# A change to a kernel

A Trainium2 kernel in raw Bass. Each change is traced through the code before it is run; then its result is given, and at the end why.

## The inputs

The reference program's inputs, by name, type and shape:

~~~text
x: float32 [8, 128, 256]
ctx_2048: float32 [8, 128, 256]
g_xattn: float32 [1]
g_ffn: float32 [1]
L0_xattn_time_decay: float32 [256]
L0_xattn_time_first: float32 [256]
L0_ffn_gate_w: float32 [16, 256]
L0_ffn_w_gate_up: float32 [16, 256, 352]
L0_ffn_w_down: float32 [16, 176, 256]
L0_ffn_shared_gate_up: float32 [256, 704]
L0_ffn_shared_down: float32 [352, 256]
~~~

## The kernel

This version passes the check below. Parts that the changes do not touch are left out, as marked.

~~~python
from contextlib import ExitStack
import concourse.bass as bass
from concourse import mybir
ALU = mybir.AluOpType
ACT = mybir.ActivationFunctionType
AX = mybir.AxisListType
F32 = mybir.dt.float32
F16 = mybir.dt.float16
BF16 = mybir.dt.bfloat16
U32 = mybir.dt.uint32
I32 = mybir.dt.int32
P = 128
EPS = 1e-5
NEG = -1e38
def gated_wkv_moe(nc, x, ctx_in, g_xattn, g_ffn, decay, first, gate_w, w_gate_up, w_down, s_gate_up, s_down, out):
    NB, T, D = x.shape
    NE, _, J2 = w_gate_up.shape
    J = J2 // 2
    S2 = s_gate_up.shape[1]
    SJ = S2 // 2
    NTOK = NB * T
    DC = D // P
    JH = J // 2
    PAIRS = 2 * NTOK
    NT = PAIRS // P + NE - 1
    NTP = 32
    SEQ = 2 * DC
    TP = T + 1
    NCH = NB // 2
    SCH = [(k * P, min(P, SJ - k * P)) for k in range((SJ + P - 1) // P)]
    assert T == P and DC == 2 and NT < NTP and JH <= P and PAIRS <= 2048
    xn_rows = nc.dram_tensor("xn_rows", (NTOK, D), F32, kind="Internal").ap()
    y_rows = nc.dram_tensor("y_rows", (PAIRS + NT * P, D), F32, kind="Internal").ap()
    with ExitStack() as ctx:
        def sb(name, shape, dt=F32):
            return ctx.enter_context(nc.sbuf_tensor(name, shape, dt))
        def psum(name, shape, dt=F32):
            return ctx.enter_context(nc.psum_tensor(name, shape, dt))
        def sem(name):
            return ctx.enter_context(nc.semaphore(name))
# ... lines 41 to 51 left out
        yw, e2v, num, den, diff = wk[:, 0:2], wk[:, 2], wk[:, 3], wk[:, 4], wk[:, 5:7]
        y2 = xg[:, 0:2 * NB, :].rearrange("p (b k) d -> p b k d", k=2)
        xn = sb("xn", [P, 4, D])
        stats = sb("stats", [P, NB, 6])
# ... lines 56 to 59 left out
        first_act = sb("first_act", [P, 1])
        kv = sb("kv", [P, NCH, 2, SEQ, TP])
        pp = sb("pp", [P, 2, SEQ, TP])
        ex = sb("ex", [P, 2, 4, SEQ, TP])
        vb = sb("vb", [P, SEQ, TP])
        aa = sb("aa", [P, SEQ, TP])
        bb = sb("bb", [P, SEQ, TP])
        decay_t = sb("decay_t", [P, SEQ, TP])
        cols = sb("cols", [P, 2, DC])
        wcol = sb("wcol", [P, DC])
        neg_cols = sb("neg_cols", [P, 2, DC])
        shift = sb("shift", [P, 2, NB])
        gates = sb("gates", [P, 2])
# ... lines 73 to 88 left out
        row_f = sb("row_f", [P, 2 * NB])
        free = ex[:].rearrange("p a k s t -> p (a k s t)")
        hot_words, tile_words = 2 * NB * P // 2, 2 * NB * NTP // 2
        row_hot = free[:, 0:hot_words].bitcast(F16).rearrange("p (q r) -> p q r", r=P)
# ... lines 93 to 126 left out
        bank_x = psum("bank_x", [P, 512])
        bank_l = psum("bank_l", [P, 512])
        bank_g = psum("bank_g", [P, 2, 512])
        bank_h = psum("bank_h", [P, 512])
        x_in = [sem(f"x_in{c}") for c in range(NCH)]
        v_in = [sem(f"v_in{c}") for c in range(NCH)]
        cols_in = sem("cols_in")
        gates_in = sem("gates_in")
        router_in = sem("router_in")
        shared_in = sem("shared_in")
        experts_in = sem("experts_in")
        xn_stored = [sem(f"xn_stored{q}") for q in range(4)]
        rows_gathered = [sem(f"rows_gathered{q}") for q in range(4)]
        rows_scattered = [sem(f"rows_scattered{q}") for q in range(2)]
        y_back = [sem(f"y_back{b}") for b in range(NB)]
        out_stored = sem("out_stored")
        dve_step = sem("dve_step")
        pool_step = sem("pool_step")
        consts_ready = sem("consts_ready")
        half_ready = sem("half_ready")
        table_loaded = sem("table_loaded")
        gates_ready = sem("gates_ready")
        w_ready = sem("w_ready")
        decay_ready = sem("decay_ready")
        var_ready = sem("var_ready")
        rstd_ready = sem("rstd_ready")
        kn_ready = sem("kn_ready")
        in_turned = sem("in_turned")
        kv_ready = sem("kv_ready")
        shift_ready = sem("shift_ready")
        xn_shift_ready = sem("xn_shift_ready")
        max_ready = sem("max_ready")
        diff_ready = sem("diff_ready")
        relu_done = sem("relu_done")
        dve_relu_done = sem("dve_relu_done")
        exps_ready = sem("exps_ready")
        vb_ready = sem("vb_ready")
        aa_ready = sem("aa_ready")
        num_ready = sem("num_ready")
        yw_ready = sem("yw_ready")
        yw_turned = sem("yw_turned")
        x1_ready = sem("x1_ready")
        xn_ready = sem("xn_ready")
        xn_turned = sem("xn_turned")
        xnT_ready = sem("xnT_ready")
        gate_turned = sem("gate_turned")
        gate_ready = sem("gate_ready")
        logits_ready = sem("logits_ready")
        lg_ready = sem("lg_ready")
        sgu_ready = sem("sgu_ready")
        sth_ready = sem("sth_ready")
        hs_ready = sem("hs_ready")
# ... lines 179 to 205 left out
        xn_dram = xn_rows.rearrange("(b t) d -> t b d", t=P)
        y_dram = y_rows[0:PAIRS, :].rearrange("(k b t) d -> t b k d", t=P, k=2)
        wgu_dram = w_gate_up.rearrange("e (c p) j -> p e c j", p=P)
        wdn_dram = w_down.rearrange("e (c p) d -> p e c d", p=JH)
# ... lines 210 to 217 left out
        def _(sp):
            for c in range(NCH):
                sp.dma_start(x1[:, 2 * c:2 * c + 2, :], x_dram[:, 2 * c:2 * c + 2, :]).then_inc(x_in[c], 16)
            for c in range(1, NCH):
                sp.dma_start(v_rows[:, 2 * c:2 * c + 2, :], v_dram[:, 2 * c:2 * c + 2, :]).then_inc(v_in[c], 16)
            sp.dma_start(gates[:, 0:1], g_xattn.rearrange("(a b) -> a b", a=1).to_broadcast([P, 1])).then_inc(gates_in, 16)
            sp.dma_start(gates[:, 1:2], g_ffn.rearrange("(a b) -> a b", a=1).to_broadcast([P, 1])).then_inc(gates_in, 16)
            sp.dma_start(gate_rows[:], gate_w).then_inc(router_in, 16)
            sp.dma_start(s_gu[:], s_gate_up.rearrange("(c p) j -> p c j", p=P)).then_inc(shared_in, 16)
            for k, (at, n) in enumerate(SCH):
                sp.dma_start(s_dn[0:n, k, :], s_down[at:at + n, :]).then_inc(shared_in, 16)
            for q in range(4):
                sp.dma_start(w_gu[:, 4 * q:4 * q + 4], wgu_dram[:, 4 * q:4 * q + 4]).then_inc(experts_in, 16)
                sp.dma_start(w_dn[:, 4 * q:4 * q + 4], wdn_dram[:, 4 * q:4 * q + 4]).then_inc(experts_in, 16)
            for b in range(NB):
                sp.wait_ge(xn_ready, b + 1)
                sp.dma_start(xn_dram[:, b, :], xn[:, b % 4, :]).then_inc(xn_stored[b % 4], 16)
            sp.wait_ge(rows_scattered[0], 16 * ((NT + 1) // 2))
            sp.wait_ge(rows_scattered[1], 16 * (NT // 2))
            sp.wait_ge(xg_turned, NT)
            for b in range(NB):
                sp.dma_start(y2[:, b], y_dram[:, b]).then_inc(y_back[b], 16)
            for b in range(NB):
                sp.wait_ge(out_ready, b + 1)
                sp.dma_start(out_dram[:, b, :], x1[:, b, :]).then_inc(out_stored, 16)
            sp.wait_ge(out_stored, 16 * NB)
        @block.gpsimd
        def _(pool):
            steps = [0]
            def do(ins):
                steps[0] += 1
                ins.then_inc(pool_step, 1)
            def settle():
                pool.wait_ge(pool_step, steps[0])
            do(pool.memset(ident[:], 0.0))
            do(pool.memset(tri[:], 1.0))
            settle()
            pool.affine_select(out=ident[:], in_=ident[:], compare_op=ALU.not_equal, fill=1.0, base=0,
# ... lines 256 to 258 left out
            def rsqrt(which, c):
                pool.wait_ge(var_ready, NCH * which + c + 1)
                pair = slice(2 * c, 2 * c + 2)
                pool.tensor_tensor(rstd[:, which, pair], vpe[:, pair], neg_half[:, pair],
                                   ALU.pow).then_inc(rstd_ready, 1)
            for c in range(NCH):
                rsqrt(0, c)
            pool.affine_select(out=tri[:], in_=tri[:], compare_op=ALU.is_gt, fill=0.0, base=0,
                               pattern=[[1, P]], channel_multiplier=-1).then_inc(consts_ready, 1)
            pool.memset(ones[:], 1.0).then_inc(consts_ready, 1)
            pool.memset(ones_f[:], 1.0).then_inc(consts_ready, 1)
            pool.memset(both[:, NB, :], 0.0).then_inc(consts_ready, 1)
            kw = dict(allow_small_or_imprecise_dtypes=True)
            pool.iota(iota_e[:], pattern=[[1, NE]], base=0, channel_multiplier=0, **kw).then_inc(consts_ready, 1)
            pool.iota(iota_t[:], pattern=[[1, NTP]], base=0, channel_multiplier=0, **kw).then_inc(consts_ready, 1)
            pool.iota(iota_r[:], pattern=[[1, P]], base=0, channel_multiplier=0, **kw).then_inc(consts_ready, 1)
            pool.iota(pair_no[:], pattern=[[NTOK, 2], [P, NB]], base=1, channel_multiplier=1, **kw).then_inc(consts_ready, 1)
            pool.iota(pad_row[:], pattern=[[P, NTP]], base=PAIRS + 1, channel_multiplier=1, **kw).then_inc(consts_ready, 1)
            def pool_difference(c):
                pool.wait_ge(max_ready, c + 1)
                if c >= 2:
                    pool.wait_ge(exps_ready, c - 1)
                pool.tensor_tensor(diff[:, c % 2], pp[:, c % 2, :, 0:T], kv[:, c, 0, :, 1:TP],
                                   ALU.subtract).then_inc(diff_ready, 1)
            for c in range(NCH):
                e1, _, e2, e2b = (ex[:, c % 2, k, :, 1:TP] for k in range(4))
                v = kv[:, c, 1, :, 1:TP]
                pool.wait_ge(exps_ready, c + 1)
                if c >= 1:
                    pool.wait_ge(aa_ready, c)
                pool.tensor_tensor(vb[:, :, 1:TP], e2b, v, ALU.mult).then_inc(vb_ready, 1)
                do(pool.tensor_tensor(e2v, e2, v, ALU.mult))
                if c == 0:
                    pool_difference(1)
                pool.wait_ge(aa_ready, c + 1)
                if c >= 1:
                    pool.wait_ge(yw_ready, c)
                do(pool.tensor_tensor(num, e1, aa[:, :, 0:T], ALU.mult))
                settle()
                pool.tensor_tensor(num, num, e2v, ALU.add).then_inc(num_ready, 1)
                if c + 2 < NCH:
                    pool_difference(c + 2)
                rsqrt(1, c)
            pool.wait_ge(tile_hot_ready, 1)
            pool.tensor_tensor(tile_val, tile_hot, pair_no[:].unsqueeze(2).to_broadcast([P, 2 * NB, NTP]),
                               ALU.mult).then_inc(tile_val_ready, 1)
            def gather(i):
                pool.indirect_dma_start(xg[:, i % 4, :], None, xn_rows,
                                        bass.IndirectOffsetOnAxis(token_u[:, i:i + 1], 0)).then_inc(rows_gathered[i % 4], 16)
            def scatter(i):
                pool.wait_ge(yt_ready, i + 1)
                pool.indirect_dma_start(y_rows, bass.IndirectOffsetOnAxis(pair_u[:, i:i + 1], 0),
                                        yt[:, i % 2, :], None).then_inc(rows_scattered[i % 2], 16)
# ... lines 312 to 314 left out
            AHEAD = 4
# ... lines 316 to 324 left out
        def _(act):
            with nc.allow_non_contiguous_dma(reason="two columns of 128 words"):
                act.dma_start(cols[:, 0, :], decay.rearrange("(c p) -> p c", p=P)).then_inc(cols_in, 16)
                act.dma_start(cols[:, 1, :], first.rearrange("(c p) -> p c", p=P)).then_inc(cols_in, 16)
            act.dma_start(v_rows[:, 0:2, :], v_dram[:, 0:2, :]).then_inc(v_in[0], 16)
            act.wait_ge(half_ready, 1)
            act.activation(first_act[:], neg_half[:, 0:1], ACT.Tanh).then_inc(table_loaded, 1)
            def exp_decay():
                act.wait_ge(cols_in, 32)
                act.activation(wcol[:], cols[:, 0, :], ACT.Exp).then_inc(w_ready, 1)
            def tanh_gates():
                act.wait_ge(gates_in, 32)
                act.activation(tg[:], gates[:], ACT.Tanh).then_inc(gates_ready, 1)
            def norm_in(b):
                act.wait_ge(shift_ready, b // 2 + 1)
                act.activation(kn[:, b, :], x1[:, b, :], ACT.Identity, bias=shift[:, 0, b:b + 1],
                               scale=rstd[:, 0, b:b + 1]).then_inc(kn_ready, 1)
            def move_kv(b):
                c = b // 2
                act.wait_ge(in_turned, b + 1)
                act.activation(kv[:, c, :, DC * (b % 2):DC * (b % 2) + DC, 1:TP],
                               bank_in[:, b % 2, :].rearrange("p (k s t) -> p k s t", k=2, s=DC),
                               ACT.Copy).then_inc(kv_ready, 1)
            def exps_in_parts(c):
                act.wait_ge(diff_ready, c + 1)
                if c == 0:
                    act.wait_ge(decay_ready, 3)
                if c >= 2:
                    act.wait_ge(yw_ready, c - 1)
                    act.wait_ge(num_ready, c - 1)
                e = ex[:, c % 2]
                for k in range(DC):
                    a = diff[:, c % 2, k:SEQ:DC, :]
                    w, u, neg_w, neg_u = wcol[:, k:k + 1], cols[:, 1, k:k + 1], neg_cols[:, 0, k:k + 1], neg_cols[:, 1, k:k + 1]
                    for kind, (scale, bias) in enumerate(((-1.0, u), (-1.0, neg_w), (1.0, neg_u), (1.0, w))):
                        if c == 0 and kind >= 2:
                            continue
                        act.activation(e[:, kind, k:SEQ:DC, 1:TP], a, ACT.Relu, bias=bias,
                                       scale=scale).then_inc(relu_done, 1)
                    if k == 0:
                        yield
                yield
                act.wait_ge(relu_done, 4 * DC * (c + 1) - 2 * DC)
                if c == 0:
                    act.wait_ge(dve_relu_done, 2 * DC)
                flat = e[:, :, :, 1:TP].rearrange("p k s t -> p (k s) t")
                act.activation(flat, flat, ACT.Exp, scale=-1.0).then_inc(exps_ready, 1)
            def exps(c):
                for _ in exps_in_parts(c):
                    pass
            def norm_xn(b):
                act.wait_ge(xn_shift_ready, b // 2 + 1)
                if b >= 4:
                    act.wait_ge(xn_stored[b % 4], 16 * (b // 4))
                    act.wait_ge(xn_turned, b // 2 - 1)
                act.activation(xn[:, b % 4, :], x1[:, b, :], ACT.Identity, bias=shift[:, 1, b:b + 1],
                               scale=rstd[:, 1, b:b + 1]).then_inc(xn_ready, 1)
            def move_xnT(c):
                act.wait_ge(xn_turned, c + 1)
                act.activation(xnT[:, 2 * c:2 * c + 2], bank_x[:].rearrange("p (b c t) -> p b c t", b=2, c=DC),
                               ACT.Copy).then_inc(xnT_ready, 1)
            def move_logits(c):
                act.wait_ge(logits_ready, c + 1)
                act.activation(lg[:, 2 * c:2 * c + 2, :],
                               bank_l[:, 2 * c * NE:(2 * c + 2) * NE].rearrange("p (b e) -> p b e", e=NE),
                               ACT.Copy).then_inc(lg_ready, 1)
            def shared_tanh(b):
                act.wait_ge(sgu_ready, b + 1)
                if b >= 2:
                    act.wait_ge(hs_ready, b - 1)
                act.activation(th[:, b % 2], sg_banks[b % 2][:, 0, 0:SJ], ACT.Tanh, scale=0.5).then_inc(sth_ready, 1)
            def move_hsT(b):
                act.wait_ge(hs_turned, b + 1)
                if b >= 2:
                    act.wait_ge(sy_ready, b - 1)
                full = SJ // P
                act.activation(hsT[:, b % 2, 0:full, :], bank_h[:, 0:full * P].rearrange("p (k t) -> p k t", t=P),
                               ACT.Copy).then_inc(hsT_ready, 1)
                rest = SCH[full][1]
                act.activation(hsT[0:rest, b % 2, full, :], bank_h[0:rest, full * P:(full + 1) * P],
                               ACT.Copy).then_inc(hsT_ready, 1)
            def move_gate():
                act.wait_ge(gate_turned, 1)
                act.activation(gate_t[:], bank_h[:, 0:DC * NE].rearrange("p (c e) -> p c e", c=DC),
                               ACT.Copy).then_inc(gate_ready, 1)
# ... lines 410 to 430 left out
            for c in range(1, NCH + 1):
                ahead = exps_in_parts(c + 1) if c + 1 < NCH else iter(())
                if c < NCH:
                    norm_xn(2 * c - 2)
# ... lines 435 to 457 left out
            move_hsT(NB - 1)
            def silu(i, par):
                act.wait_ge(gu_ready, i + 1)
                act.activation(sg[:, par, :], gu_bank[par][:, 0:J], ACT.Silu).then_inc(sg_ready, 1)
            def move_y(i, par, reused):
                act.wait_ge(y_ready, i + 1)
                if reused is not None:
                    act.wait_ge(rows_scattered[par], reused)
                act.activation(yt[:, par, :], yo_bank[par][:, 0:D], ACT.Copy).then_inc(yt_ready, 1)
            for i in range(4):
                silu(i, i % 2)
# ... lines 469 to 477 left out
            act.wait_ge(esub_ready, 2)
            act.activation(esub, esub, ACT.Exp).then_inc(eexp_ready, 1)
            act.activation(etop[:], etop[:], ACT.Exp).then_inc(eexp_ready, 1)
        @block.tensor
        def _(pe):
            pe.wait_ge(consts_ready, 1)
            def turn_in(b):
                c = b // 2
                pe.wait_ge(kn_ready, b + 1)
                pe.wait_ge(v_in[c], 16)
                if b >= 2:
                    pe.wait_ge(kv_ready, b - 1)
                for s, rows in enumerate((kn, v_rows)):
                    for k in range(DC):
                        at = (s * DC + k) * P
                        mm = pe.transpose(bank_in[:, b % 2, at:at + P], rows[:, b, k * P:(k + 1) * P], ident[:])
                mm.then_inc(in_turned, 1)
            def turn_yw(c):
                pe.wait_ge(yw_ready, c + 1)
                if c >= 2:
                    pe.wait_ge(sy_added, 2 * c - 3)
                for s in range(SEQ):
                    mm = pe.transpose(bank_y[:, s * P:(s + 1) * P], yw[:, c % 2, s, :], ident[:])
                mm.then_inc(yw_turned, 1)
            def turn_xn(c):
                pe.wait_ge(xn_ready, 2 * c + 2)
                if c >= 2:
                    pe.wait_ge(sy_added, 2 * c - 2)
                for n in range(2):
                    for k in range(DC):
                        at = (DC * n + k) * P
                        mm = pe.transpose(bank_x[:, at:at + P], xn[:, (2 * c + n) % 4, k * P:(k + 1) * P], ident[:])
                mm.then_inc(xn_turned, 1)
            def logits(c):
                pe.wait_ge(xnT_ready, c + 1)
                if c == 0:
                    pe.wait_ge(gate_ready, 1)
                else:
                    pe.wait_ge(lg_ready, c)
                for b in (2 * c, 2 * c + 1):
                    for k in range(DC):
                        mm = pe.matmul(bank_l[:, b * NE:(b + 1) * NE], xnT[:, b, k, :], gate_t[:, k, :],
                                       start=(k == 0), stop=(k == DC - 1))
                mm.then_inc(logits_ready, 1)
            def shared_up(b):
                if b == 0:
                    pe.wait_ge(shared_in, 16 * (1 + len(SCH)))
                if b == 1:
                    pe.wait_ge(kv_ready, NB)
                if b >= 2:
                    pe.wait_ge(hs_ready, b - 1)
                for n in range(2):
                    for k in range(DC):
                        mm = pe.matmul(sg_banks[b % 2][:, n, 0:SJ], xnT[:, b, k, :], s_gu[:, k, n * SJ:(n + 1) * SJ],
                                       start=(k == 0), stop=(k == DC - 1))
                mm.then_inc(sgu_ready, 1)
            def turn_hs(b):
                pe.wait_ge(hs_ready, b + 1)
                if b >= 1:
                    pe.wait_ge(hsT_ready, 2 * b)
                for k, (at, n) in enumerate(SCH):
                    mm = pe.transpose(bank_h[0:n, k * P:(k + 1) * P], hs[:, b % 2, at:at + n], ident[:])
                mm.then_inc(hs_turned, 1)
            def shared_down(b):
                pe.wait_ge(hsT_ready, 2 * b + 2)
                if b % 2 == 0 and b < NB - 2:
                    pe.wait_ge(x1_ready, b // 2 + 2)
                elif b % 2 == 1:
                    pe.wait_ge(xnT_ready, min(b // 2 + 2, NCH))
                if b >= 2:
                    pe.wait_ge(sy_added, b - 1)
                for k, (at, n) in enumerate(SCH):
                    mm = pe.matmul(sy_bank[b % 2][:, 0:D], hsT[0:n, b % 2, k, :], s_dn[0:n, k, :],
                                   start=(k == 0), stop=(k == len(SCH) - 1))
                mm.then_inc(sy_ready, 1)
# ... lines 553 to 560 left out
            for c in range(NCH):
                if c == 2:
                    turn_hs(0)
                if c >= 1:
                    turn_xn(c - 1)
# ... lines 566 to 569 left out
                if c >= 2:
                    shared_up(2 * c - 2)
                    turn_hs(2 * c - 3)
                turn_yw(c)
                if c >= 2:
                    shared_down(2 * c - 3)
                    turn_hs(2 * c - 2)
                    shared_up(2 * c - 1)
                if c == 1:
                    shared_up(0)
                    shared_up(1)
            turn_xn(NCH - 1)
            logits(NCH - 1)
            turn_hs(NB - 3)
            shared_down(NB - 4)
            pe.wait_ge(both_ready, 1)
            pe.wait_ge(consts_ready, 10)
            pe.matmul(bank_l[:, 0:(NB + 1) * NE], tri[:], both[:].rearrange("p b e -> p (b e)"), start=True, stop=False)
            for b in range(NB):
                mm = pe.matmul(bank_l[:, (b + 1) * NE:(NB + 1) * NE].rearrange("p (b e) -> p b e", e=NE), ones[:],
                               both[:, b:b + 1, :].to_broadcast([P, NB - b, NE]), start=False, stop=(b == NB - 1))
            mm.then_inc(ranks_ready, 1)
            shared_up(NB - 2)
            shared_up(NB - 1)
            shared_down(NB - 3)
            pe.wait_ge(tile_val_ready, 1)
            for q in range(2 * NB):
                pe.wait_ge(hot_ready, q + 1)
                mm = pe.matmul(bank_l[:, 0:NTP], row_hot[:, q, :], tile_val[:, q, :], start=(q == 0), stop=(q == 2 * NB - 1))
            mm.then_inc(table_ready, 1)
            turn_hs(NB - 2)
            shared_down(NB - 2)
            turn_hs(NB - 1)
            shared_down(NB - 1)
            def turn_x(i, par, q4, landed):
                pe.wait_ge(rows_gathered[q4], landed)
                for k in range(DC):
                    mm = pe.transpose(t_bank[par][:, k * P:(k + 1) * P], xg[:, q4, k * P:(k + 1) * P], ident[:])
                mm.then_inc(xg_turned, 1)
            def gate_up(i, par, expert):
                pe.wait_ge(xgT_ready, i + 1)
                for k in range(DC):
                    mm = pe.matmul(gu_bank[par][:, 0:J2], xgT[:, par, k, :],
                                   w_gu[:, bass.ds(expert, 1), k, :].rearrange("p a j -> p (a j)"),
                                   start=(k == 0), stop=(k == DC - 1))
                mm.then_inc(gu_ready, 1)
            def turn_h(i, par):
                pe.wait_ge(h_ready, i + 1)
                for k in range(2):
                    mm = pe.transpose(ht_bank[par][0:JH, k * P:(k + 1) * P], h[:, par, k * JH:(k + 1) * JH], ident[:])
                mm.then_inc(h_turned, 1)
            def down(i, par, expert, reused=True):
                pe.wait_ge(hT_ready, i + 1)
                if reused:
                    pe.wait_ge(yt_ready, i - 1)
                for k in range(2):
                    mm = pe.matmul(yo_bank[par][:, 0:D], hT[:, par, k, :],
                                   w_dn[:, bass.ds(expert, 1), k, :].rearrange("p a d -> p (a d)"),
                                   start=(k == 0), stop=(k == 1))
                mm.then_inc(y_ready, 1)
            def owner_of(i):
                return pe.value_load(owner[0:1, bass.ds(i, 1)], min_val=0, max_val=NE - 1)
            def edge(i):
                if i < NT:
                    gate_up(i, i % 2, owner_of(i))
                if 1 <= i <= NT:
                    turn_h(i - 1, (i - 1) % 2)
                if i + 1 < NT:
                    turn_x(i + 1, (i + 1) % 2, (i + 1) % 4, 16 * ((i + 1) // 4 + 1))
                if i >= 2:
                    down(i - 2, i % 2, owner_of(i - 2), reused=(i >= 4))
# ... lines 641 to 647 left out
            ROUNDS = (NT - 4) // 4
            with pe.Fori(0, ROUNDS) as r:
                owners = []
                for u in range(4):
                    i = 4 * r + (4 + u)
                    owners.append(owner_of(i))
                    gate_up(i, u % 2, owners[u])
                    before = owners[u - 2] if u >= 2 else owner_of(4 * r + (2 + u))
                    turn_h(4 * r + (3 + u), (u + 1) % 2)
                    turn_x(None, (u + 1) % 2, (u + 1) % 4, 16 * r + (32 if u < 3 else 48))
                    down(4 * r + (2 + u), u % 2, before)
            for i in range(4 + 4 * ROUNDS, NT + 2):
                edge(i)
        @block.vector
        def _(dve):
            steps = [0]
            def do(ins):
                steps[0] += 1
                ins.then_inc(dve_step, 1)
                return steps[0]
            def need(n):
                dve.wait_ge(dve_step, n)
            def settle():
                need(steps[0])
            do(dve.memset(kv[:, :, 0, :, 0:1].rearrange("p c s o -> p c (s o)"), NEG))
            do(dve.memset(decay_t[:], 0.0))
            do(dve.memset(ex[:, :, :, :, 0:1].rearrange("p a k s o -> p (a k) (s o)"), 0.0))
            do(dve.memset(vb[:, :, 0:1], 0.0))
            do(dve.memset(ends[:, 0:1], 0.0))
            settle()
            do(dve.memset(decay_t[:, :, 0:1], NEG))
            def variance(which, c):
                a = do(dve.bn_stats(stats[:, 2 * c, :], x1[:, 2 * c, :]))
                b = do(dve.bn_stats(stats[:, 2 * c + 1, :], x1[:, 2 * c + 1, :]))
                need(a)
                do(dve.bn_aggr(mv[:, 2 * c, :], stats[:, 2 * c, :]))
                need(b)
                do(dve.bn_aggr(mv[:, 2 * c + 1, :], stats[:, 2 * c + 1, :]))
                settle()
                dve.tensor_scalar(vpe[:, 2 * c:2 * c + 2], mv[:, 2 * c:2 * c + 2, 1], EPS, None,
                                  ALU.add).then_inc(var_ready, 1)
            def shifts(c):
                dve.wait_ge(rstd_ready, c + 1)
                pair = slice(2 * c, 2 * c + 2)
                dve.scalar_tensor_tensor(shift[:, 0, pair], mv[:, pair, 0], -1.0, rstd[:, 0, pair], ALU.mult,
                                         ALU.mult).then_inc(shift_ready, 1)
            def running_max(c):
                dve.wait_ge(kv_ready, 2 * c + 2)
                dve.tensor_tensor_scan(pp[:, c % 2].rearrange("p s t -> p (s t)"),
                                       decay_t[:].rearrange("p s t -> p (s t)"),
                                       kv[:, c, 0].rearrange("p s t -> p (s t)"), NEG, ALU.add,
                                       ALU.max).then_inc(max_ready, 1)
            def first_difference():
                dve.wait_ge(max_ready, 1)
                dve.tensor_tensor(diff[:, 0], pp[:, 0, :, 0:T], kv[:, 0, 0, :, 1:TP],
                                  ALU.subtract).then_inc(diff_ready, 1)
                dve.wait_ge(diff_ready, 1)
                for k in range(DC):
                    a = diff[:, 0, k:SEQ:DC, :]
                    dve.tensor_scalar(ex[:, 0, 2, k:SEQ:DC, 1:TP], a, cols[:, 1, k:k + 1], 0.0, ALU.subtract,
                                      ALU.max).then_inc(dve_relu_done, 1)
                    dve.tensor_scalar(ex[:, 0, 3, k:SEQ:DC, 1:TP], a, wcol[:, k:k + 1], 0.0, ALU.add,
                                      ALU.max).then_inc(dve_relu_done, 1)
            def recurrence(c, after_sum, before_den, after_den):
                par = c % 2
                e1, e1b, e2, e2b = (ex[:, par, k] for k in range(4))
                flat = "p s t -> p (s t)"
                dve.wait_ge(exps_ready, c + 1)
                b = do(dve.tensor_tensor_scan(bb[:].rearrange(flat), e1b.rearrange(flat), e2b.rearrange(flat), 0.0,
                                              ALU.mult, ALU.add))
                after_sum()
                need(b)
                d = do(dve.tensor_tensor(den, e1[:, :, 1:TP], bb[:, :, 0:T], ALU.mult))
                dve.wait_ge(vb_ready, c + 1)
                dve.tensor_tensor_scan(aa[:].rearrange(flat), e1b.rearrange(flat), vb[:].rearrange(flat), 0.0,
                                       ALU.mult, ALU.add).then_inc(aa_ready, 1)
                before_den()
                need(d)
                n = do(dve.tensor_tensor(den, den, e2[:, :, 1:TP], ALU.add))
                if c == 2:
                    shared_h(0)
                need(n)
                r = do(dve.reciprocal(den, den))
                after_den()
                need(r)
                dve.wait_ge(num_ready, c + 1)
                if c >= 2:
                    dve.wait_ge(yw_turned, c - 1)
                dve.tensor_tensor(yw[:, par], num, den, ALU.mult).then_inc(yw_ready, 1)
            def add_yw(c):
                dve.wait_ge(yw_turned, c + 1)
                rows = x1[:, 2 * c:2 * c + 2, :]
                dve.scalar_tensor_tensor(rows, bank_y[:].rearrange("p (b d) -> p b d", b=2), tg[:, 0:1], rows, ALU.mult,
                                         ALU.add).then_inc(x1_ready, 1)
                dve.wait_ge(x1_ready, c + 1)
            def shift_xn(c):
                dve.wait_ge(rstd_ready, NCH + c + 1)
                pair = slice(2 * c, 2 * c + 2)
                dve.scalar_tensor_tensor(shift[:, 1, pair], mv[:, pair, 0], -1.0, rstd[:, 1, pair], ALU.mult,
                                         ALU.mult).then_inc(xn_shift_ready, 1)
            def shared_h(b):
                par = b % 2
                dve.wait_ge(sth_ready, b + 1)
                if b >= 2:
                    dve.wait_ge(hs_turned, b - 1)
                do(dve.scalar_tensor_tensor(hs[:, par], th[:, par], 1.0, sg_banks[par][:, 0, 0:SJ], ALU.add, ALU.mult))
                settle()
                dve.scalar_tensor_tensor(hs[:, par], sg_banks[par][:, 1, 0:SJ], 0.5, hs[:, par], ALU.mult,
                                         ALU.mult).then_inc(hs_ready, 1)
            def add_shared(b):
                dve.wait_ge(sy_ready, b + 1)
                dve.scalar_tensor_tensor(x1[:, b, :], sy_bank[b % 2][:, 0:D], tg[:, 1:2], x1[:, b, :], ALU.mult,
                                         ALU.add).then_inc(sy_added, 1)
            def norm_last_xn():
                dve.wait_ge(rstd_ready, 2 * NCH)
                for b in (NB - 2, NB - 1):
                    dve.wait_ge(xn_stored[b % 4], 16 * (b // 4))
                    dve.wait_ge(xn_turned, b // 2 - 1)
                    dve.tensor_scalar(xn[:, b % 4, :], x1[:, b, :], mv[:, b, 0:1], rstd[:, 1, b:b + 1], ALU.subtract,
                                      ALU.mult).then_inc(xn_ready, 1)
            def choose(c):
                dve.wait_ge(lg_ready, c + 1)
                do(dve.max(top[:, 2 * c, :], lg[:, 2 * c, :]))
                n = do(dve.max(top[:, 2 * c + 1, :], lg[:, 2 * c + 1, :]))
                need(n - 1)
                do(dve.max_index(topi[:, 2 * c, :], top[:, 2 * c, :], lg[:, 2 * c, :]))
                need(n)
                do(dve.max_index(topi[:, 2 * c + 1, :], top[:, 2 * c + 1, :], lg[:, 2 * c + 1, :]))
            def decays():
                dve.wait_ge(w_ready, 1)
                do(dve.tensor_copy(neg_cols[:, 0], wcol[:]))
                dve.tensor_scalar(neg_cols[:, 1], cols[:, 1], -1.0, None, ALU.mult).then_inc(decay_ready, 1)
                settle()
                dve.tensor_scalar(wcol[:], wcol[:], -1.0, None, ALU.mult).then_inc(decay_ready, 1)
                dve.wait_ge(decay_ready, 2)
                for k in range(DC):
                    at = decay_t[:, k:SEQ:DC, 1:TP]
                    ins = dve.tensor_scalar(at, at, wcol[:, k:k + 1], None, ALU.add)
                    if k == DC - 1:
                        ins.then_inc(decay_ready, 1)
                    else:
                        do(ins)
            def input_variance(c):
                dve.wait_ge(x_in[c], 16)
                variance(0, c)
# ... lines 793 to 804 left out
            for c in range(NCH):
                def after_sum():
                    if c >= 1:
                        shift_xn(c - 1)
                def before_den():
                    if c == 0:
                        running_max(1)
                        dve.wait_ge(gates_ready, 1)
                def after_den():
                    if c >= 2:
                        shared_h(2 * c - 3)
                        add_shared(2 * c - 4)
                recurrence(c, after_sum, before_den, after_den)
                if c + 2 < NCH:
                    running_max(c + 2)
                if c >= 2:
                    shared_h(2 * c - 2)
                add_yw(c)
                variance(1, c)
# ... lines 824 to 827 left out
            norm_last_xn()
            shared_h(NB - 3)
            choose(NCH - 1)
            settle()
# ... lines 832 to 835 left out
            settle()
            dve.tensor_tensor(both[:, 0:NB, :], mask[:, 0], mask[:, 1], ALU.add).then_inc(both_ready, 1)
            add_shared(NB - 4)
            dve.wait_ge(ranks_ready, 1)
            total = bank_l[:, NB * NE:(NB + 1) * NE]
            do(dve.tensor_scalar(count_u[:], total, float(P - 1), None, ALU.add))
            settle()
            do(dve.tensor_single_scalar(tiles_u[:], count_u[:], 7, ALU.logical_shift_right))
            settle()
            do(dve.tensor_tensor_scan(ends[:, 1:NE + 1], ones_f[:], tiles_u[:], 0.0, ALU.mult, ALU.add))
            settle()
            do(dve.scalar_tensor_tensor(slot_e, ends[:, 0:NE].unsqueeze(1).to_broadcast([P, NB, NE]), float(P),
                                        bank_l[:, 0:NB * NE].rearrange("p (b e) -> p b e", e=NE), ALU.mult, ALU.add))
            settle()
            for k in range(2):
                do(dve.tensor_tensor(slot_m[:, k], mask[:, k], slot_e, ALU.mult))
            settle()
            with nc.allow_low_precision(reason="whole numbers below 4096"):
                do(dve.tensor_reduce(slot_u[:], slot_m.rearrange("p k b e -> p (k b) e"), AX.X, ALU.add))
            settle()
            do(dve.tensor_single_scalar(row_u[:], slot_u[:], P - 1, ALU.bitwise_and))
            do(dve.tensor_single_scalar(tile_u[:], slot_u[:], 7, ALU.logical_shift_right))
            settle()
            row_f_made = do(dve.tensor_copy(row_f[:], row_u[:]))
            dve.tensor_tensor(tile_hot, iota_t[:].unsqueeze(1).to_broadcast([P, 2 * NB, NTP]),
                              tile_u[:].unsqueeze(2).to_broadcast([P, 2 * NB, NTP]), ALU.is_equal).then_inc(tile_hot_ready, 1)
            need(row_f_made)
            for q in range(2 * NB):
                dve.tensor_scalar(row_hot[:, q, :], iota_r[:], row_f[:, q:q + 1], None,
                                  ALU.is_equal).then_inc(hot_ready, 1)
            shared_h(NB - 2)
            dve.wait_ge(table_ready, 1)
            do(dve.scalar_tensor_tensor(pad_val[:], bank_l[:, 0:NTP], 0.0, pad_row[:], ALU.is_equal, ALU.mult))
            settle()
            dve.scalar_tensor_tensor(pair_u[:], bank_l[:, 0:NTP], -1.0, pad_val[:], ALU.add,
                                     ALU.add).then_inc(indices_ready, 1)
            dve.wait_ge(indices_ready, 1)
            dve.tensor_single_scalar(token_u[:], pair_u[:], NTOK - 1, ALU.bitwise_and).then_inc(indices_ready, 1)
            shared_h(NB - 1)
            add_shared(NB - 3)
            do(dve.tensor_tensor(ended, ends[0:1, 1:NE + 1].unsqueeze(1).to_broadcast([1, NTP, NE]),
                                 iota_t[0:1, :].unsqueeze(2).to_broadcast([1, NTP, NE]), ALU.is_le))
            settle()
            do(dve.tensor_reduce(owner_f[:], ended, AX.X, ALU.add))
            settle()
            dve.tensor_scalar(owner[:], owner_f[:], float(NE - 1), None, ALU.min).then_inc(owner_ready, 1)
            add_shared(NB - 2)
            add_shared(NB - 1)
            def move_x(i, par):
                dve.wait_ge(xg_turned, i + 1)
                dve.tensor_copy(xgT[:, par].rearrange("p c t -> p (c t)"), t_bank[par][:, 0:DC * P]).then_inc(xgT_ready, 1)
            def gated(i, par):
                dve.wait_ge(sg_ready, i + 1)
                dve.tensor_tensor(h[:, par, :], sg[:, par, :], gu_bank[par][:, J:J2], ALU.mult).then_inc(h_ready, 1)
            def move_h(i, par):
                dve.wait_ge(h_turned, i + 1)
                dve.tensor_copy(hT[:, par].rearrange("p c t -> p (c t)"), ht_bank[par][0:JH, 0:2 * P]).then_inc(hT_ready, 1)
            def edge(i):
                if 1 <= i <= NT:
                    move_h(i - 1, (i - 1) % 2)
                if i + 1 < NT:
                    move_x(i + 1, (i + 1) % 2)
                if i < NT:
                    gated(i, i % 2)
# ... lines 900 to 909 left out
            dve.tensor_tensor(esub, lg[:], top[:, :, 0:1].to_broadcast([P, NB, NE]),
                              ALU.subtract).then_inc(esub_ready, 1)
            dve.tensor_tensor(etop[:], top[:, :, 1], top[:, :, 0], ALU.subtract).then_inc(esub_ready, 1)
            dve.wait_ge(eexp_ready, 2)
            do(dve.tensor_reduce(esum[:], esub, AX.X, ALU.add))
            settle()
            do(dve.reciprocal(esum[:], esum[:]))
            settle()
            do(dve.tensor_scalar(wts[:, 0], esum[:], tg[:, 1:2], None, ALU.mult))
            settle()
            do(dve.tensor_tensor(wts[:, 1], wts[:, 0], etop[:], ALU.mult))
            settle()
            def first_choice(b):
                dve.wait_ge(y_back[b], 16)
                return do(dve.scalar_tensor_tensor(x1[:, b, :], y2[:, b, 0, :], wts[:, 0, b:b + 1], x1[:, b, :],
                                                   ALU.mult, ALU.add))
            def second_choice(b, n):
                need(n)
                dve.scalar_tensor_tensor(x1[:, b, :], y2[:, b, 1, :], wts[:, 1, b:b + 1], x1[:, b, :], ALU.mult,
                                         ALU.add).then_inc(out_ready, 1)
            ahead = first_choice(0)
            for b in range(1, NB):
                done, ahead = ahead, first_choice(b)
                second_choice(b - 1, done)
            second_choice(NB - 1, ahead)
_INS = ['x', 'ctx_2048', 'g_xattn', 'g_ffn', 'L0_xattn_time_decay', 'L0_xattn_time_first', 'L0_ffn_gate_w',
        'L0_ffn_w_gate_up', 'L0_ffn_w_down', 'L0_ffn_shared_gate_up', 'L0_ffn_shared_down']
def kernel(**inputs):
    import numpy as np
    import concourse.bacc as bacc
    from concourse.bass_utils import run_bass_kernel_spmd
    nc = bacc.Bacc("TRN2", target_bir_lowering=False, num_devices=1)
    arrays, args = {}, []
    for name in _INS:
        a = np.ascontiguousarray(inputs[name])
        arrays[f"in_{name}"] = a
        args.append(nc.dram_tensor(f"in_{name}", a.shape, mybir.dt.from_np(a.dtype), kind="ExternalInput").ap())
    out = nc.dram_tensor("out", inputs['x'].shape, F32, kind="ExternalOutput").ap()
    gated_wkv_moe(nc, *args, out)
    r = run_bass_kernel_spmd(nc, [arrays], core_ids=[0])
    return r.results[0]["out"]
~~~

## The check

Each version is built for the chip and then run in the instruction-level simulator with its race detector on. The run must end, and the outputs must be finite and agree with the reference within bounds. A version can fail by a data race, a semaphore race, a deadlock, NaN or inf, wrong values, a read of memory that it has not written, or a refusal by the build. The simulator fills memory that was never written with NaN and refuses most reads of bytes that still belong to an earlier tile. The race detector takes semaphore waits and drains, with what follows from them, as order. Queue order serves between TensorE's matmuls and transposes, except in the row-tile case below; on another engine it does not order a compute instruction's write after an earlier compute instruction's read, whatever the distance. It also counts as data races, when nothing orders them, two engines on one PSUM bank and 32-partition quadrant, reads included; two matmuls from different row tiles of one tiling mode into one bank and quadrant; and two Pool instructions in which different Q7 cores both read or both write the same 16 partitions, the cores being counted from each operand's start partition. A wait on an engine's compute instruction covers its earlier compute instructions. Most reads of SBUF or PSUM bytes last written under another tensor's name are refused, padding included.

## Change 1, to the kernel above

~~~diff
--- before.py
+++ after.py
@@ -160,6 +160,7 @@
         relu_done = sem("relu_done")
         dve_relu_done = sem("dve_relu_done")
         exps_ready = sem("exps_ready")
+        outer_exps_ready = sem("outer_exps_ready")
         vb_ready = sem("vb_ready")
         aa_ready = sem("aa_ready")
         num_ready = sem("num_ready")
@@ -235,8 +236,10 @@
             sp.wait_ge(rows_scattered[0], 16 * ((NT + 1) // 2))
             sp.wait_ge(rows_scattered[1], 16 * (NT // 2))
             sp.wait_ge(xg_turned, NT)
-            for b in range(NB):
+            for b in range(NB - 1):
                 sp.dma_start(y2[:, b], y_dram[:, b]).then_inc(y_back[b], 16)
+            for k in range(2):
+                sp.dma_start(y2[:, NB - 1, k], y_dram[:, NB - 1, k]).then_inc(y_back[NB - 1], 16)
             for b in range(NB):
                 sp.wait_ge(out_ready, b + 1)
                 sp.dma_start(out_dram[:, b, :], x1[:, b, :]).then_inc(out_stored, 16)
@@ -277,16 +280,17 @@
             def pool_difference(c):
                 pool.wait_ge(max_ready, c + 1)
                 if c >= 2:
-                    pool.wait_ge(exps_ready, c - 1)
+                    pool.wait_ge(outer_exps_ready, c - 1)
                 pool.tensor_tensor(diff[:, c % 2], pp[:, c % 2, :, 0:T], kv[:, c, 0, :, 1:TP],
                                    ALU.subtract).then_inc(diff_ready, 1)
             for c in range(NCH):
-                e1, _, e2, e2b = (ex[:, c % 2, k, :, 1:TP] for k in range(4))
+                _, e2b, e1, e2 = (ex[:, c % 2, k, :, 1:TP] for k in range(4))
                 v = kv[:, c, 1, :, 1:TP]
                 pool.wait_ge(exps_ready, c + 1)
                 if c >= 1:
                     pool.wait_ge(aa_ready, c)
                 pool.tensor_tensor(vb[:, :, 1:TP], e2b, v, ALU.mult).then_inc(vb_ready, 1)
+                pool.wait_ge(outer_exps_ready, c + 1)
                 do(pool.tensor_tensor(e2v, e2, v, ALU.mult))
                 if c == 0:
                     pool_difference(1)
@@ -352,23 +356,25 @@
                 if c >= 2:
                     act.wait_ge(yw_ready, c - 1)
                     act.wait_ge(num_ready, c - 1)
-                e = ex[:, c % 2]
-                for k in range(DC):
-                    a = diff[:, c % 2, k:SEQ:DC, :]
-                    w, u, neg_w, neg_u = wcol[:, k:k + 1], cols[:, 1, k:k + 1], neg_cols[:, 0, k:k + 1], neg_cols[:, 1, k:k + 1]
-                    for kind, (scale, bias) in enumerate(((-1.0, u), (-1.0, neg_w), (1.0, neg_u), (1.0, w))):
-                        if c == 0 and kind >= 2:
-                            continue
-                        act.activation(e[:, kind, k:SEQ:DC, 1:TP], a, ACT.Relu, bias=bias,
-                                       scale=scale).then_inc(relu_done, 1)
-                    if k == 0:
-                        yield
-                yield
-                act.wait_ge(relu_done, 4 * DC * (c + 1) - 2 * DC)
-                if c == 0:
-                    act.wait_ge(dve_relu_done, 2 * DC)
-                flat = e[:, :, :, 1:TP].rearrange("p k s t -> p (k s) t")
-                act.activation(flat, flat, ACT.Exp, scale=-1.0).then_inc(exps_ready, 1)
+                relus = 4 * DC * c - (2 * DC if c else 0)
+                for half in range(2):
+                    for k in range(DC):
+                        a = diff[:, c % 2, k:SEQ:DC, :]
+                        w, u, neg_w, neg_u = (wcol[:, k:k + 1], cols[:, 1, k:k + 1], neg_cols[:, 0, k:k + 1],
+                                              neg_cols[:, 1, k:k + 1])
+                        args = ((-1.0, neg_w), (1.0, w)) if half == 0 else ((-1.0, u), (1.0, neg_u))
+                        for n, (scale, bias) in enumerate(args):
+                            if c == 0 and n == 1:
+                                continue
+                            act.activation(ex[:, c % 2, 2 * half + n, k:SEQ:DC, 1:TP], a, ACT.Relu, bias=bias,
+                                           scale=scale).then_inc(relu_done, 1)
+                            relus += 1
+                    yield
+                    act.wait_ge(relu_done, relus)
+                    if c == 0:
+                        act.wait_ge(dve_relu_done, DC * (half + 1))
+                    e = ex[:, c % 2, 2 * half:2 * half + 2, :, 1:TP].rearrange("p k s t -> p (k s) t")
+                    act.activation(e, e, ACT.Exp, scale=-1.0).then_inc(outer_exps_ready if half else exps_ready, 1)
             def exps(c):
                 for _ in exps_in_parts(c):
                     pass
@@ -592,12 +598,12 @@
             shared_up(NB - 2)
             shared_up(NB - 1)
             shared_down(NB - 3)
+            turn_hs(NB - 2)
             pe.wait_ge(tile_val_ready, 1)
             for q in range(2 * NB):
                 pe.wait_ge(hot_ready, q + 1)
                 mm = pe.matmul(bank_l[:, 0:NTP], row_hot[:, q, :], tile_val[:, q, :], start=(q == 0), stop=(q == 2 * NB - 1))
             mm.then_inc(table_ready, 1)
-            turn_hs(NB - 2)
             shared_down(NB - 2)
             turn_hs(NB - 1)
             shared_down(NB - 1)
@@ -703,20 +709,21 @@
                                   ALU.subtract).then_inc(diff_ready, 1)
                 dve.wait_ge(diff_ready, 1)
                 for k in range(DC):
-                    a = diff[:, 0, k:SEQ:DC, :]
-                    dve.tensor_scalar(ex[:, 0, 2, k:SEQ:DC, 1:TP], a, cols[:, 1, k:k + 1], 0.0, ALU.subtract,
-                                      ALU.max).then_inc(dve_relu_done, 1)
-                    dve.tensor_scalar(ex[:, 0, 3, k:SEQ:DC, 1:TP], a, wcol[:, k:k + 1], 0.0, ALU.add,
-                                      ALU.max).then_inc(dve_relu_done, 1)
+                    dve.tensor_scalar(ex[:, 0, 1, k:SEQ:DC, 1:TP], diff[:, 0, k:SEQ:DC, :], wcol[:, k:k + 1], 0.0,
+                                      ALU.add, ALU.max).then_inc(dve_relu_done, 1)
+                for k in range(DC):
+                    dve.tensor_scalar(ex[:, 0, 3, k:SEQ:DC, 1:TP], diff[:, 0, k:SEQ:DC, :], cols[:, 1, k:k + 1], 0.0,
+                                      ALU.subtract, ALU.max).then_inc(dve_relu_done, 1)
             def recurrence(c, after_sum, before_den, after_den):
                 par = c % 2
-                e1, e1b, e2, e2b = (ex[:, par, k] for k in range(4))
+                e1b, e2b, e1, e2 = (ex[:, par, k] for k in range(4))
                 flat = "p s t -> p (s t)"
                 dve.wait_ge(exps_ready, c + 1)
                 b = do(dve.tensor_tensor_scan(bb[:].rearrange(flat), e1b.rearrange(flat), e2b.rearrange(flat), 0.0,
                                               ALU.mult, ALU.add))
                 after_sum()
                 need(b)
+                dve.wait_ge(outer_exps_ready, c + 1)
                 d = do(dve.tensor_tensor(den, e1[:, :, 1:TP], bb[:, :, 0:T], ALU.mult))
                 dve.wait_ge(vb_ready, c + 1)
                 dve.tensor_tensor_scan(aa[:].rearrange(flat), e1b.rearrange(flat), vb[:].rearrange(flat), 0.0,
@@ -859,11 +866,11 @@
             row_f_made = do(dve.tensor_copy(row_f[:], row_u[:]))
             dve.tensor_tensor(tile_hot, iota_t[:].unsqueeze(1).to_broadcast([P, 2 * NB, NTP]),
                               tile_u[:].unsqueeze(2).to_broadcast([P, 2 * NB, NTP]), ALU.is_equal).then_inc(tile_hot_ready, 1)
+            shared_h(NB - 2)
             need(row_f_made)
             for q in range(2 * NB):
                 dve.tensor_scalar(row_hot[:, q, :], iota_r[:], row_f[:, q:q + 1], None,
                                   ALU.is_equal).then_inc(hot_ready, 1)
-            shared_h(NB - 2)
             dve.wait_ge(table_ready, 1)
             do(dve.scalar_tensor_tensor(pad_val[:], bank_l[:, 0:NTP], 0.0, pad_row[:], ALU.is_equal, ALU.mult))
             settle()
@@ -924,6 +931,8 @@
                 return do(dve.scalar_tensor_tensor(x1[:, b, :], y2[:, b, 0, :], wts[:, 0, b:b + 1], x1[:, b, :],
                                                    ALU.mult, ALU.add))
             def second_choice(b, n):
+                if b == NB - 1:
+                    dve.wait_ge(y_back[b], 32)
                 need(n)
                 dve.scalar_tensor_tensor(x1[:, b, :], y2[:, b, 1, :], wts[:, 1, b:b + 1], x1[:, b, :], ALU.mult,
                                          ALU.add).then_inc(out_ready, 1)
~~~

### Trace

1. The hunks, in order.
 - a: new semaphore `outer_exps_ready`.
 - b: SP reads back block NB-1 of `y2` in two DMAs (k=0, 1), both on `y_back[NB - 1]`.
 - c: Pool's `pool_difference` and main loop: `ex` slots renamed, waits on `outer_exps_ready`.
 - d: ACT's `exps_in_parts`: two halves, each with relus and an Exp; `relu_done`, `dve_relu_done`, `exps_ready`, `outer_exps_ready`.
 - e: PE issues `turn_hs(NB - 2)` before the table matmuls; `bank_h`, `bank_l`, `hs_turned`.
 - f: DVE's `first_difference` and `recurrence`: slots renamed, new wait.
 - g: DVE's `shared_h(NB - 2)` ahead of the `row_hot` loop.
 - h: `second_choice` waits for 32 on the last `y_back`.

2. Slot meaning. In the earlier code the kinds were 0 = e1 (-1, u), 1 = e1b (-1, neg_w), 2 = e2 (1, neg_u), 3 = e2b (1, w). Now half 0 writes slots 0, 1 with (-1, neg_w), (1, w), which are e1b, e2b; half 1 writes slots 2, 3 with (-1, u), (1, neg_u), which are e1, e2. DVE unpacks `e1b, e2b, e1, e2` and Pool unpacks `_, e2b, e1, e2`. DVE's relus for chunk 0 put `+ wcol` in slot 1 and `- cols[:, 1]` in slot 3, with `wcol` already negated by `decays`. All three agree. Column 0 of all four slots is still zeroed by the unchanged memset.

3. Counts in hunk d, with DC=2.
 - c=0: `relus` starts at 0; half 0 issues n=0 for k=0, 1, so it waits for 2; half 1 waits for 4. DVE supplies the skipped n=1 slots: the waits are `DC * (half + 1)` = 2 and 4, and DVE's first two increments are slot 1, the last two slot 3.
 - c=1: starts at 8-4=4, waits for 8, then 12.
 - c=2: starts at 16-4=12, waits for 16, then 20.
 
 Each Exp follows exactly the relus of its own half. Relus of one half never touch the slots that the other half's Exp reads.

4. Generator yields: before, one after k==0 and one after the loop; now one per half. Still two, so the callers in left-out lines see the same number of resumptions.

5. Is `diff` overwritten before half 1 reads it? Pool writes diff[c % 2] for c>=2 after `outer_exps_ready` >= c-1, the second Exp of chunk c-2. That Exp waited for all of that chunk's relus, and for chunk 0 also for `dve_relu_done` 4. All readers are covered.

6. Is `ex[c % 2]` overwritten early for c>=2? ACT still waits `yw_ready` c-1 and `num_ready` c-1. DVE's reads of chunk c-2 precede that yw, and Pool's reads of e1, e2, e2b precede that num. Closed by those waits.

7. Reads of slots 2, 3: Pool waits `outer_exps_ready` c+1 before e2v and before num; DVE waits the same before `den` from e1, and the later `den + e2` comes after it. The bb scan, the aa scan and vb need only slots 0, 1, covered by `exps_ready` c+1. `pp` reuse by `running_max(c + 2)` still follows `exps_ready`, which followed `diff_ready` c+1.

8. Can the new waits form a cycle? ACT emits the outer Exp at its final resumption, the place where the old single Exp stood. DVE used to wait for that at the head of `recurrence`; now it waits later for the same thing. Nothing ACT needs before that point has moved behind it. `pool_difference(1)` follows Pool's wait for outer Exp 1, which ACT reaches with DVE's first difference alone. No cycle.

9. Hunks e and g. PE's `turn_hs(NB - 2)` waits `hs_ready` NB-1, given by DVE's `shared_h(NB - 2)`, which now precedes the `hot_ready` increments. That one waits `sth_ready` NB-1, hence `shared_up(NB - 2)`, earlier on PE, and `hs_turned` NB-3, also earlier. Had only PE moved, DVE could still issue the hots first; with both moved, neither waits on the other's later work. `bank_h` is free by the wait `hsT_ready` 2*(NB-2). `bank_l` is unaffected: DVE's reads for `slot_e` precede `hot_ready` 1. `need(row_f_made)` asks for a smaller step than `shared_h`'s `settle()` already reached, so it closes. `row_hot` lies over `ex`; the last Pool reads precede `num_ready` NCH and the last ACT writes precede `outer_exps_ready` NCH, both waited for by DVE. Where `hs` and `th` lie is in left-out lines.

10. Hunk b, shapes. `y2[:, NB - 1, k]` is [128, D] and `y_dram[:, NB - 1, k]` is [t, D], matching, with 128 partitions outermost. The preceding `rows_scattered` and `xg_turned` waits still stand before all of them.

11. Hunk b against h, the values. SP issues, with no wait between them:
`sp.dma_start(y2[:, NB - 1, k], y_dram[:, NB - 1, k]).then_inc(y_back[NB - 1], 16)` for k=0 and k=1. The semaphore ends at 32. DVE's consumers are `first_choice(NB - 1)`, with `dve.wait_ge(y_back[b], 16)`, then a read of `y2[:, b, 0, :]`; and `second_choice(NB - 1)`, with the wait for 32.

12. Does 16 mean that the k=0 transfer has landed? The Trainium skill's page on DMA: Bandwidth & Descriptors says that a DMA runs on up to sixteen engines that finish independently, which its semaphore counts, and that with two DMAs in flight on one semaphore a wait for the first multiple of 16 can pass before the first has fully landed, because early completions of the second fill the count. Here, for instance, 12 engines done with k=0 and 4 already done with k=1 sum to 16 while four engines of k=0 are outstanding. The order of issue on SP does not help; the same page says that completion is not first-in-first-out per issuing engine.

13. Could something else order k=0 before the read? `first_choice(b)` is preceded on DVE by work on block b-1 and its `y_back`, another semaphore. DMAs for other blocks say nothing about k=0 of the last. Nothing between the two SP issues waits on `y_back[NB - 1]`. So the wait for 16 can be met by different increments, and the read of `y2[:, NB - 1, 0, :]` depends on which. The wait for 32 in `second_choice` is sound, being the total, but it comes after `first_choice(NB - 1)` has been issued.

14. Is this a pattern that the passing code already uses safely? Its printed multi-DMA semaphores are waited on at the total (`gates_in` 32, `cols_in` 32, `shared_in` 16*(1+len(SCH))). For `xn_stored[b % 4]`, a reused slot's later store waits for `xn_ready`, whose producer waited for the earlier store's count. The waits on `experts_in` are left out. The partial wait on `y_back[NB - 1]` has neither protection.

15. Weighing. The exponent split, slot renaming and PE/DVE moves hold by the counts of steps 2 to 9. The one fault is the partial wait of step 12: the structure is present on every schedule, and its nature is a wait that two DMAs' increments can jointly meet. The unordered read of `y2` is its consequence, so the semaphore race is the forecast, with a data race as the less likely name for it.

Verdict before the run: it fails with a semaphore race (chance of passing: 5 in 100).

### Result

The version failed with a semaphore race.

~~~text
SemaphoreRace: DVE (I-2046) waits for semaphore $130 y_back7 >= 16, which can be met by SP (I-100) (incremented it to 16) and also by SP (I-101) (incremented it to 32): on hardware the wait may pass after either.
~~~

## Trying a fix

Step 12 found this fault: the message's `y_back7` is `y_back[NB - 1]`, I-100 and I-101 are the k=0 and k=1 loads, and I-2046 waits in `first_choice(NB - 1)`. Each load needs its own semaphore; waiting there for 32 would undo the split.

~~~diff
--- before.py
+++ after.py
@@ -139,5 +139,5 @@
         rows_gathered = [sem(f"rows_gathered{q}") for q in range(4)]
         rows_scattered = [sem(f"rows_scattered{q}") for q in range(2)]
-        y_back = [sem(f"y_back{b}") for b in range(NB)]
+        y_back = [sem(f"y_back{b}") for b in range(NB + 1)]
         out_stored = sem("out_stored")
         dve_step = sem("dve_step")
@@ -240,5 +240,5 @@
                 sp.dma_start(y2[:, b], y_dram[:, b]).then_inc(y_back[b], 16)
             for k in range(2):
-                sp.dma_start(y2[:, NB - 1, k], y_dram[:, NB - 1, k]).then_inc(y_back[NB - 1], 16)
+                sp.dma_start(y2[:, NB - 1, k], y_dram[:, NB - 1, k]).then_inc(y_back[NB - 1 + k], 16)
             for b in range(NB):
                 sp.wait_ge(out_ready, b + 1)
@@ -933,5 +933,5 @@
             def second_choice(b, n):
                 if b == NB - 1:
-                    dve.wait_ge(y_back[b], 32)
+                    dve.wait_ge(y_back[NB], 16)
                 need(n)
                 dve.scalar_tensor_tensor(x1[:, b, :], y2[:, b, 1, :], wts[:, 1, b:b + 1], x1[:, b, :], ALU.mult,
~~~

`y_back[NB - 1]` now counts only the k=0 load and `y_back[NB]` only the k=1 load, so each wait for 16 is met by one DMA and covers exactly the half read after it. The patch takes one more semaphore; with `y_back7` at $130 the limit of 256 is likely not reached, though some declarations are left out. A fault hidden behind the first stays possible, but the counts of steps 3 to 9 hold. Chance of passing: 92 in 100.

The patched version passed the check.

The run confirms that one semaphore per load removes the race; the patched version was not run on a chip. The patch cures the fault and gives up no overlap and no part of the change, at the cost of one semaphore. An SP wait for `y_back[NB - 1]` at 16 before the k=1 load would also do, but would serialize the two loads. The other hunks passed only together, so none is proven alone.

## Why change 1 failed

The rule that decides the case comes from the message and from the Trainium skill's page "DMA: Bandwidth & Descriptors": on a semaphore that two DMAs in flight share, the first multiple of 16 does not identify the first DMA. Before the change each `y_back[b]` had one load, so 16 could only be that load's completion.

A chip would be exposed as well: the page reports stale data seen on trn2 under this arrangement. Whether this kernel reads stale `y2` on a chip was not tried.

The trace in hindsight. Step 12 decided it, with step 13 ruling out another order.

One aside is false. In step 14, "Its printed multi-DMA semaphores are waited on at the total" omits `rows_gathered`, waited on in `turn_x` at counts that rise by 16 with each reuse of a slot, and `rows_scattered`, which `move_y` waits on at a count `reused` that left-out callers pass.

Steps 4 and 8 rested partly on left-out callers of the generators, step 9 on left-out buffers. The patched version keeps those hunks and passes, which settles them together for the simulator. The 12 and 4 of step 12 are an illustration.

To carry over. When one DMA is split into two on the same semaphore, check every wait below the new total: unless the second issue is ordered after that wait, or after the first DMA's full count has arrived, wait for the total or give each DMA its own semaphore.
